# A change to a kernel

A Trainium2 kernel in raw Bass. Each change is traced through the code before it is run; then its result is given, and at the end why.

## The inputs

From the reference program:

~~~python
kernel_name = 'mk_adj_resnorm_d2_adj_256_1ca573'
~~~

The reference program's inputs, by name, type and shape:

~~~text
x: float32 [8, 2048, 256]
adj: float32 [8, 2048, 2048]
L0_gnn_weight: float32 [256, 256]
L0_gnn_bias: float32 [256]
L1_gnn_epsilon: float32 []
L1_gnn_W1: float32 [256, 1024]
L1_gnn_b1: float32 [1024]
L1_gnn_rms_weight: float32 [1024]
L1_gnn_W2: float32 [1024, 256]
L1_gnn_b2: float32 [256]
~~~

## The kernel

This version passes the check below. Parts that the changes do not touch are left out, as marked.

~~~python
from contextlib import ExitStack
import concourse.bass as bass
from concourse import mybir
F32 = mybir.dt.float32
F32R = mybir.dt.float32r
ALU = mybir.AluOpType
ACT = mybir.ActivationFunctionType
P = 128
QUADS = 4
QP = P // QUADS
LN_EPS = 1e-5
DEG_EPS = 1e-5
# ... lines 13 to 15 left out
def build(nc, x, adj, w0, bias0, eps, w1, b1, rms_w, w2, b2, y):
    B, N, D = x.shape
    H = w1.shape[1]
    NT = N // P
    CH = 512
    NJ = N // CH
    TPC = CH // P
    DK = D // P
    HK = H // P
    QW = N // QUADS
    UT = 2
    UPC = NT // UT
    UNITS = 2 * NJ * UPC
    RING = 3
    assert D == 256 and QW == CH and UPC == 8 and TPC == QUADS and DK == 2
    adj_rows = adj.rearrange("b (Q k a) (q f) -> b k q a Q f", Q=QUADS, a=QP, q=QUADS)
    adj_nodes = adj.rearrange("b (q t c) m -> b t q c m", q=QUADS, c=QP)
# ... lines 33 to 39 stand in the diff
            return both.enter_context(nc.sbuf_tensor(name, shape, dt))
        def keep_sem(name):
            return both.enter_context(nc.semaphore(name))
        ident = keep("ident", [P, P])
        at_offset = nc.sbuf_base
        at = keep("at", [P, NT, N])
        def in_at(name, shape, block, dt=F32):
# ... lines 47 to 53 stand in the diff
        sum_rows = keep("sum_rows", [P, N])
        agg_offset = nc.sbuf_base
        agg = keep("agg", [P, 2, DK, CH], F32R)
# ... lines 57 to 63 stand in the diff
        shared = locals()
        aggregate(nc, shared)
        dense(nc, shared)
SHIFTS = (9, 25)
POOL_UNITS = ((1, 4, 7), (1, 3), (3,), (2, 5), (1, 3, 7), (2, 6), (2, 6), (1, 3, 6))
DVE_SUMS = (13,)
PART_TILES = 8
FOLD_AT = (7, 0)
# ... lines 72 to 76 left out
        (7, 1): [8], (7, 2): [9], (7, 4): [10], (7, 5): [11], (8, 1): [12], (8, 2): [13], (8, 5): [14], (8, 6): [15]}
ROWS_AT = {(4, 6): [0], (5, 0): [1], (5, 1): [2], (5, 2): [3], (5, 3): [4], (5, 5): [5], (5, 6): [6], (6, 2): [7],
           (6, 3): [8], (6, 5): [9], (6, 6): [10], (7, 0): [11], (7, 1): [12], (7, 2): [13], (7, 3): [15], (7, 7): [14]}
X_PAIR_AT = {(7, p): [p] for p in range(8)}
X_FEAT_AT = {(7, 5): [0], (7, 6): [1], (7, 7): [2], (8, 0): [3], (8, 1): [4], (8, 2): [5], (8, 3): [6], (8, 4): [7]}
X1_FEAT_AT = {(3, 4): [0], (3, 5): [1], (3, 6): [2], (3, 7): [3], (4, 2): [4], (4, 3): [5], (4, 7): [6, 7]}
def aggregate(nc, g):
    B, N, D, NT, CH, NJ, TPC, DK, UT, UPC, UNITS, RING = (
# ... lines 85 to 92 stand in the diff
    CPB = 2 * NJ
    LU = NJ * UPC
    XS = 4
    X1S = 2 * TPC
    PAIRS = NT // UT
    assert (UNITS + len(SHIFTS)) % RING == 0
    with ExitStack() as ctx:
        def sb(name, shape, dt=F32):
            return ctx.enter_context(nc.sbuf_tensor(name, shape, dt))
        def sem(name):
            return ctx.enter_context(nc.semaphore(name))
        feat_offset = nc.sbuf_base
        feat = sb("feat", [P, NT, 2, D], F32R)
        unit_hi = sb("unit_hi", [P, RING, UT * CH], F32R)
        unit_lo = sb("unit_lo", [P, RING, UT * CH], F32R)
        w0s = sb("w0s", [P, DK, 2, D], F32R)
        fold = sb("fold", [P, P])
        bias = sb("bias", [P, D])
        eps_sb = sb("eps_sb", [P, 1])
        third = sb("third", [P, QUADS, CH])
        x_in = third[:, 0:2, :].rearrange("p q (s d) -> p (q s) d", d=D)
        y_lo = third[:, 2, :].rearrange("p (s d) -> p s d", d=D)
        part = sb("part", [P, NT, QUADS])
        sums = sb("sums", [P, NT])
        deg = sb("deg", [P, NT])
        dinv = sb("dinv", [P, NT])
        minus_half = sb("minus_half", [P, NT])
        wait_here = sb("wait_here", [P, 1])
        ln_eps = sb("ln_eps", [P, TPC])
        stats = sb("stats", [P, 6])
        mean_var = sb("mean_var", [P, TPC, 2])
        var_eps = sb("var_eps", [P, TPC])
        rstd = sb("rstd", [P, TPC])
        w0_in = sum_rows[:, 0:DK * D].rearrange("p (k d) -> p k d", d=D)
        w1_in = x1[:, :, :].rearrange("p (k i) n -> p k (i n)", k=DK)
        w2_in = sum_rows[:, :].rearrange("p (h d) -> p h d", d=D)
        agg_ps = [[psum[2 * s + ob] for ob in range(DK)] for s in range(2)]
        y_ps = psum[4:8]
        fold_ps = psum[7]
        feat_rows = [nc.alloc_sbuf_tensor_at(f"feat_rows{i}", [P, QUADS, CH], F32,
                                             offset=feat_offset + i * QUADS * CH * 4)[:, :, :] for i in range(4)]
        feat_x = nc.alloc_sbuf_tensor_at("feat_x", [P, NT, 2, D], F32, offset=feat_offset)
        places = [third[:, :, :], x1_rows[:, :, :], agg_rows[:, :, :], *feat_rows,
                  sum_rows[:, :].rearrange("p (q f) -> p q f", q=QUADS)]
        THIRD, X1_PLACE, AGG_PLACE, FEAT_PLACE, SUM_PLACE = 0, 1, 2, 3, 7
        FIRST_PLACES = [3, 4, 5, 6, 0, 1, 2, 3, 4, 5, 6, 0, 1, 2, 0, 1]
# ... lines 139 to 156 left out
        hi_ready = sem("hi_ready")
        dve_lo = sem("dve_lo")
        pool_lo = sem("pool_lo")
        unit_free = sem("unit_free")
        feat_hi = sem("feat_hi")
        feat_lo = sem("feat_lo")
        agg_hi = sem("agg_hi")
        agg_lo = sem("agg_lo")
# ... lines 165 to 179 left out
        def over_batches(eng, body):
            with eng.Fori(0, last_batch) as b:
# ... lines 182 to 187 left out
        def at_unit(c, u):
            j = c % NJ
            return at[:, UT * u:UT * u + UT, j * CH:(j + 1) * CH]
# ... lines 191 to 197 left out
        def wait_lo(eng, b, n):
            p = pool_units(n)
            if n - p:
                eng.wait_ge(dve_lo, b * (UNITS - POOL_TOTAL) + n - p)
            if p:
                eng.wait_ge(pool_lo, b * POOL_TOTAL + p)
# ... lines 204 to 255 left out
        def _(sp):
            sp.dma_start(w0_in, g["w0"].rearrange("(k p) d -> p k d", p=P)).then_inc(consts_in, 16)
            sp.dma_start(bias[:, :], g["bias0"].to_broadcast([P, D])).then_inc(consts_in, 16)
            sp.dma_start(eps_sb[:, :], g["eps"].to_broadcast([P, 1])).then_inc(consts_in, 16)
            with nc.allow_non_contiguous_dma(reason="a hidden unit's bias and weight go to its partition"):
                sp.dma_start(b1_sb[:, :], g["b1"].rearrange("(h p) -> p h", p=P)).then_inc(consts_in, 16)
                sp.dma_start(rms_sb[:, :], g["rms_w"].rearrange("(h p) -> p h", p=P)).then_inc(consts_in, 16)
            def wait_all(*waits):
                values = [v if isinstance(v, int) else sp.to_reg(v) for _, v in waits]
                for (semaphore, _), value in zip(waits, values):
                    sp.wait_ge(semaphore, value)
            def load_rows(b, k, first, *waits):
                rows = [adj_rows[b, k, q] for q in range(QUADS)]
                wait_all(*waits)
                for q in range(QUADS):
                    sp.dma_start(rows_view(k, first)[QP * q:QP * (q + 1), :, :], rows[q])\
# ... lines 272 to 278 left out
            def load_later(b, k):
# ... lines 280 to 283 left out
                elif before is not None:
                    load_rows(b + 1, k, False, (transposed, (b + 1) * NT + before + 1))
                elif s == THIRD:
                    load_rows(b + 1, k, False, (summed, (b + 1) * NT + 1))
                elif s == SUM_PLACE:
# ... lines 289 to 292 left out
            def load_x_pair(b, p, *waits):
                src = [x_pairs[b, q][:, UT * p:UT * (p + 1), :] for q in range(QUADS)]
                wait_all(*waits)
                for q in range(QUADS):
                    dst = feat_x[QP * q:QP * (q + 1), UT * p:UT * (p + 1), 1, :]
                    sp.dma_start(dst, src[q]).then_inc(x_pair_in[p], 16)
            def load_x(b, t):
                src = [x_rows[b, t, q] for q in range(QUADS)]
# ... lines 301 to 304 left out
                for q in range(QUADS):
                    sp.dma_start(x_in[QP * q:QP * (q + 1), t % XS, :], src[q]).then_inc(x_loaded[t % XS], 16)
            def store_x1(b, j):
                dst = x1_scratch[b * NJ + j]
                src = x1[:, TPC * (j % 2):TPC * (j % 2 + 1), :].rearrange("p t d -> p (t d)")
                sp.wait_ge(x1_ready, b * NT + TPC * (j + 1))
                sp.dma_start(dst, src).then_inc(x1_stored[j % 2], 16)
            for k in range(NT):
                load_first(k)
                if k + 1 == FEATS_FREE:
                    for p in range(PAIRS):
                        s = FEAT_PLACE + p // 2
                        used = max(n for n in range(NT) if FIRST_PLACES[n] == s)
                        load_x_pair(0, p, (act_summed, used + 1), (transposed, used + 1))
            def body(b, is_last):
                if not is_last:
                    sp.to_reg(b * (N * D) * 4)
                for c in range(1, CPB + 1):
                    for u in range(UPC):
# ... lines 324 to 333 left out
                        for p in X_PAIR_AT.get((c, u), []):
                            load_x_pair(b + 1, p, (unit_free, b * UNITS + (CPB - 1) * UPC + p + 1 + RING))
                        for k in ROWS_AT.get((c, u), []):
                            load_later(b, k)
                if is_last:
                    load_for_dense()
            def load_for_dense():
                sp.wait_ge(x1_stored[0], B * (NJ // 2) * 16)
                sp.wait_ge(x1_stored[1], B * (NJ // 2) * 16)
                sp.wait_ge(feat_lo, B * 2 * NT)
                sp.wait_ge(transposed, B * NT)
# ... lines 345 to 353 stand in the diff
                sp.wait_ge(stored, B * NJ // 2 * 16)
        @block.scalar
        def _(act):
            def sum_first(k):
                if k in DVE_SUMS:
                    return
                act.wait_ge(*rows_here(0, k, True))
# ... lines 361 to 363 left out
                for q in range(QUADS):
                    last = act.activation(y_ps[q][:, :], rows_view(k, True)[:, q, :], ACT.Copy,
                                          accum_out=part[:, k, q:q + 1])
                last.then_inc(act_summed, 1)
            def sum_part(b, k):
                act.wait_ge(*rows_here(b + 1, k, False))
                act.wait_ge(act_summed, ACT_TILES + b * PART_TILES + k)
                for q in range(QUADS):
                    last = act.activation(y_ps[q][:, :], rows_view(k, False)[:, q, :], ACT.Copy,
                                          accum_out=part[:, k, q:q + 1])
                last.then_inc(act_summed, 1)
            def load_nodes(b, t):
# ... lines 376 to 381 left out
                for q in range(QUADS):
                    act.dma_start(sum_rows[QP * q:QP * (q + 1), :], rows[q]).then_inc(sum_rows_in, 16)
            def sum_nodes(b, t):
                act.wait_ge(sum_rows_in, (b * NODE_TILES + t - PART_TILES + 1) * 16 * QUADS)
                act.activation(sum_rows[:, :], sum_rows[:, :], ACT.Copy, accum_out=sums[:, t:t + 1])\
# ... lines 387 to 393 left out
            def split_x1(b, t):
                act.wait_ge(unit_free, b * UNITS + LU - UPC + t // UT + 1 + RING)
                act.wait_ge(x1_ready, b * NT + t + 1)
                act.copy(feat[:, t, 0, :], x1[:, t % X1S, :]).then_inc(feat_hi, 1)
            def split_unit(b, c, u):
                if c < NJ and u == 0:
                    act.wait_ge(transposed, b * NT + TPC * (c + 1))
                if c >= NJ and u == 0:
                    act.wait_ge(eps_added, b * NT + TPC * (c - NJ + 1))
                act.wait_ge(unit_free, b * UNITS + RING + units_before(c * UPC + u))
                act.copy(ring_view(unit_hi, c, u), at_unit(c, u)).then_inc(hi_ready, 1)
            def split_agg(b, c):
# ... lines 406 to 423 stand in the diff
                act.wait_ge(y_ready, b * NT + t + 1)
# ... lines 425 to 431 stand in the diff
                sum_first(k)
            for p in range(3):
                for t in range(UT * p, UT * (p + 1)):
                    split_x(0, t)
            def unit(b, c, u):
                for p in X_FEAT_AT.get((c, u), []) if c == CPB else []:
                    for t in range(UT * p, UT * (p + 1)):
                        split_x(b, t)
                split_unit(b, c % CPB, u)
            for u in range(UPC):
                unit(0, CPB, u)
            def body(b, is_last):
                for c in range(1, CPB):
                    for u in range(UPC):
                        if u == 2:
                            split_agg(b, c - 1)
# ... lines 448 to 465 left out
                        elif c == CPB - 1 and u == 2:
                            act.wait_ge(w_in, 2 * 16)
                            wait_lo(act, b, LU + (NJ - 1) * UPC + 2)
                            act.copy(w1s[:, 0, :, :], w1_in).then_inc(w_hi, 1)
                            act.copy(w2s[:, :, 0, :], w2_in).then_inc(w_hi, 1)
                if is_last:
                    split_agg(b, CPB - 1)
                    store_agg(b, CPB - 1)
                    return
                for u in range(UPC):
                    if u == 2:
                        split_agg(b, CPB - 1)
                    if u == 3:
                        store_agg(b, CPB - 1)
                    unit(b + 1, CPB, u)
            over_batches(act, body)
        @block.gpsimd
        def _(pool):
# ... lines 484 to 486 left out
            pool.memset(ident[:, :], 0.0).then_inc(pool_consts, 1)
            pool.wait_ge(pool_consts, 2)
            pool.affine_select(out=ident[:, :], in_=ident[:, :], compare_op=ALU.not_equal, fill=1.0, base=0,
# ... lines 490 to 496 left out
            def split_unit(b, c, u):
                pool.wait_ge(hi_ready, b * UNITS + c * UPC + u + 1)
                pool.tensor_tensor(ring_view(unit_lo, c, u), at_unit(c, u),
                                   ring_view(unit_hi, c, u).bitcast(F32), ALU.subtract).then_inc(pool_lo, 1)
# ... lines 501 to 515 left out
            def body(b, is_last):
                for c in range(1, CPB):
# ... lines 518 to 531 left out
        def _(dve):
            dve.sem_inc(summed, 1)
            dve.sem_inc(y_used, 2)
            dve.sem_inc(agg_lo, 2)
            def transpose_rows(b, k, first):
                dve.wait_ge(*rows_here(b, k, first))
                src = rows_view(k, first).rearrange("p q (t c) -> p q t c", c=QP)
                dst = at[:, :, k * P:(k + 1) * P].rearrange("p t (q a) -> p q t a", a=QP)
                dve.transpose(dst, src).then_inc(transposed, 1)
# ... lines 541 to 546 left out
            def split_x(b, t):
                dve.wait_ge(feat_hi, b * 2 * NT + t + 1)
                dve.scalar_tensor_tensor(feat[:, t, 1, :], feat_x[:, t, 1, :], dinv[:, t:t + 1],
                                         feat[:, t, 0, :].bitcast(F32), op0=ALU.mult, op1=ALU.subtract)\
                    .then_inc(feat_lo, 1)
            def split_x1(b, t):
                dve.wait_ge(feat_hi, b * 2 * NT + NT + t + 1)
                dve.tensor_tensor(feat[:, t, 1, :], x1[:, t % X1S, :], feat[:, t, 0, :].bitcast(F32), ALU.subtract)\
                    .then_inc(feat_lo, 1)
            def split_unit(b, c, u):
# ... lines 557 to 559 left out
                dve.tensor_tensor(ring_view(unit_lo, c, u), at_unit(c, u),
                                  ring_view(unit_hi, c, u).bitcast(F32), ALU.subtract).then_inc(dve_lo, 1)
            def find_deg(b, tiles):
                dve.wait_ge(sums_folded, b + 1)
                folded = fold_ps[:, 0:tiles * QUADS].rearrange("p (t q) -> p t q", q=QUADS)
                for q in range(QUADS):
                    rows = slice(q * QP, (q + 1) * QP)
                    last = dve.tensor_scalar(deg[rows, 0:tiles], folded[rows, :, q], DEG_EPS, None, op0=ALU.add)
                if tiles < NT:
                    dve.wait_ge(node_summed, b * NODE_TILES)
# ... lines 570 to 576 stand in the diff
                last.then_inc(agg_lo, 1)
            dve.wait_ge(w0_hi, 1)
            dve.tensor_tensor(w0s[:, :, 1, :], w0_in, w0s[:, :, 0, :].bitcast(F32), ALU.subtract)\
                .then_inc(w0_ready, 1)
            for k in range(NT):
                sum_first(k)
                transpose_rows(0, k, True)
            find_deg(0, NT)
# ... lines 585 to 587 left out
            def unit(b, c, u):
# ... lines 589 to 591 left out
                split_unit(b, c % CPB, u)
            for u in range(UPC):
                unit(0, CPB, u)
            def body(b, is_last):
                def add_up(t):
# ... lines 597 to 603 left out
                    x1_t = x1[:, t % X1S, :]
# ... lines 605 to 614 left out
                    last = dve.bn_aggr(mean_var[:, t % TPC, :], stats[:, :])
                    if t % TPC == TPC - 1:
                        last.then_inc(var_ready, 1)
                def normalise(j):
                    dve.wait_ge(rstd_ready, b * NJ + j + 1)
                    for i in range(TPC):
                        t = TPC * j + i
                        dve.tensor_scalar(x1[:, t % X1S, :], x1[:, t % X1S, :], mean_var[:, i, 0:1], rstd[:, i:i + 1],
                                          op0=ALU.subtract, op1=ALU.mult).then_inc(x1_ready, 1)
                def add_eps(j):
                    wait_lo(dve, b, UPC * (j + 1))
                    for t in range(TPC * j, TPC * (j + 1)):
                        diag = at[:, t, t * P:(t + 1) * P]
                        dve.scalar_tensor_tensor(diag, ident[:, :], eps_sb[:, 0:1], diag, op0=ALU.mult,
# ... lines 629 to 633 left out
                for c in range(1, CPB):
                    for u in range(UPC):
                        if c <= NJ and u == 3:
                            add_eps(c - 1)
                        if u == 2:
                            split_agg(b, c - 1)
# ... lines 640 to 655 left out
                        elif c == CPB - 1 and u == 4:
                            dve.wait_ge(w_hi, 1)
                            dve.tensor_tensor(w1s[:, 1, :, :], w1_in, w1s[:, 0, :, :].bitcast(F32), ALU.subtract)\
                                .then_inc(w_ready, 1)
                            dve.wait_ge(w_hi, 2)
                            dve.tensor_tensor(w2s[:, :, 1, :], w2_in, w2s[:, :, 0, :].bitcast(F32), ALU.subtract)\
                                .then_inc(w_ready, 1)
                if is_last:
                    split_agg(b, CPB - 1)
                    return
                for u in range(UPC):
                    if u == 2:
                        split_agg(b, CPB - 1)
                    unit(b + 1, CPB, u)
                    for k in T_AT.get((CPB, u), []):
# ... lines 671 to 673 left out
        def _(pe):
            pe.sem_inc(unit_free, RING)
# ... lines 676 to 683 left out
            def body(b, is_last):
                def times_w(j):
                    pe.wait_ge(agg_lo, b * CPB + j + 3)
# ... lines 687 to 689 left out
                    for i in range(TPC):
                        cols = slice(i * P, (i + 1) * P)
                        for k in range(DK):
                            pe.matmul(y_ps[i][:, :], agg[:, 0, k, cols], w0s[:, k, :, :].rearrange("p h d -> p (h d)"),
                                      start=(k == 0), stop=False)
                            last = pe.matmul(y_ps[i][:, 0:D], agg[:, 1, k, cols], w0s[:, k, 0, :],
                                             start=False, stop=(k == DK - 1))
                        last.then_inc(y_ready, 1)
                for c in range(CPB):
                    for u in range(UPC):
# ... lines 700 to 704 left out
                        if u == 0:
                            pe.wait_ge(agg_lo, b * CPB + c + 1)
# ... lines 707 to 714 left out
                        for tt in range(UT):
                            t = UT * u + tt
                            for ob in range(DK):
                                out = agg_ps[c % 2][ob][:, :]
                                f_hi = feat[:, t, 0, ob * P:(ob + 1) * P]
                                f_lo = feat[:, t, 1, ob * P:(ob + 1) * P]
                                pe.matmul(out, f_hi, hi[:, tt, :], start=(t == 0), stop=False)
                                pe.matmul(out, f_hi, lo[:, tt, :], start=False, stop=False)
                                last = pe.matmul(out, f_lo, hi[:, tt, :], start=False, stop=(t == NT - 1))
                        last.then_inc(unit_free, 1)
            over_batches(pe, body)
# ... lines 726 to 733 stand in the diff
        def sb(name, shape, dt=F32):
            return ctx.enter_context(nc.sbuf_tensor(name, shape, dt))
        def sem(name):
            return ctx.enter_context(nc.semaphore(name))
        b2_sb = sb("b2_sb", [P, D])
        ones = sb("ones", [P, P])
        minus_half4 = sb("minus_half4", [P, TPC])
        wait_here2 = sb("wait_here2", [P, 1])
        ln_eps4 = sb("ln_eps4", [P, TPC])
        x1_in = sb("x1_in", [P, 2, TPC, D])
# ... lines 744 to 750 stand in the diff
        out = sb("out", [P, 2, TPC, D])
        bstats = sb("bstats", [P, TPC, 6])
        mv = sb("mv", [P, TPC, 2])
        vare = sb("vare", [P, TPC])
        rstd2 = sb("rstd2", [P, TPC])
        h_ps = psum[0:2]
        o_ps = psum[2:6]
        sq_ps = psum[6]
        r_ps = psum[7]
        last_ps = [*h_ps, sq_ps, r_ps]
        b2_in = sem("b2_in")
# ... lines 762 to 767 stand in the diff
        sq_summed = sem("sq_summed")
        mean_ready = sem("mean_ready")
        rms_ready = sem("rms_ready")
        r_spread = sem("r_spread")
        z_ready = sem("z_ready")
        act_ready = sem("act_ready")
        shi_ready = sem("shi_ready")
# ... lines 775 to 782 left out
        rstd2_ready = sem("rstd2_ready")
        out_ready = sem("out_ready")
        out_stored = [sem(f"out_stored{s}") for s in range(2)]
        block = ctx.enter_context(nc.Block())
        def wait(eng, semaphore, value):
            if not isinstance(value, int) or value > 0:
                eng.wait_ge(semaphore, value)
# ... lines 790 to 802 stand in the diff
            return last_ps if isinstance(m, int) and NJ * m + o == NC - 1 else o_ps
        def there(m, o, back):
            if isinstance(m, int):
                return 0 <= NJ * m + o - back < NC
            return True
        def used(m, o):
            return m * (NJ // 2) + o // 2
        @block.sync
        def _(sp):
# ... lines 812 to 826 stand in the diff
                                 x1_scratch[NJ * m + o - 2]).then_inc(x1_here[o % 2], 16)
                if there(m, o, 3):
                    b, j = (m, o - 3) if o >= 3 else (m - 1, o - 3 + NJ)
                    wait(sp, out_ready, (NJ * m + o - 3) * TPC + TPC)
                    for q in range(QUADS):
                        sp.dma_start(y_rows[b, q][:, TPC * j:TPC * (j + 1), :],
                                     out[QP * q:QP * (q + 1), (o - 3) % 2, :, :])\
                            .then_inc(out_stored[(o - 3) % 2], 16)
            over_steps(sp, step)
            for s in range(2):
# ... lines 837 to 842 stand in the diff
                act.wait_ge(z_ready, n + 1)
                act.activation(cur, cur, ACT.Silu, scale=rms_sb[:, h:h + 1]).then_inc(act_ready, 1)
# ... lines 845 to 850 stand in the diff
                    return
                act.wait_ge(h_ready, i * HK + h + 1)
                if h == 0:
                    wait(act, sq_summed, i - 1)
                    if isinstance(m, int) and i == FILL:
                        act.wait_ge(squared, FILL * HK)
                else:
                    wait(act, sq_added, (i - 1) * (HK - 1) + h)
                dst = sq[:, h, :] if h else sum_sq[:, o % 2, :]
# ... lines 860 to 865 stand in the diff
                        wait(act, slo_ready, (i - 2) * HK + h + 1)
                        act.activation(hid[:, o % 2, h, :], h_ps[h % 2][:, :], ACT.Identity,
                                       bias=b1_sb[:, h:h + 1]).then_inc(h_ready, 1)
                        if h:
                            square(m, o, h - 1)
                    square(m, o, HK - 1)
                if there(m, o, 1):
                    for h in range(HK):
                        activate(m, o - 1, h)
            over_steps(act, step)
        @block.gpsimd
        def _(pool):
# ... lines 878 to 882 left out
            def add_square(m, o, h):
                i = NJ * m + o
                pool.wait_ge(squared, i * HK + h + 1)
                wait(pool, sq_added, i * (HK - 1) + h - 1)
                pool.tensor_tensor(sum_sq[:, o % 2, :], sum_sq[:, o % 2, :], sq[:, h, :], ALU.add)\
                    .then_inc(sq_added, 1)
            def step(m, o):
                i = NJ * m + o
                if there(m, o, 1):
                    pool.wait_ge(mean_ready, i)
                    pool.tensor_tensor(rms_inv[:, :], mean_sq[:, :], minus_half4[:, :], ALU.pow).then_inc(rms_ready, 1)
                if there(m, o, 0):
                    for h in (1, 2):
                        add_square(m, o, h)
                if there(m, o, 3):
                    pool.wait_ge(o_var, i - 2)
                    pool.tensor_tensor(vare[:, :], mv[:, :, 1], ln_eps4[:, :], ALU.add).then_inc(vare_ready, 1)
                    pool.wait_ge(vare_ready, i - 2)
                    pool.tensor_tensor(rstd2[:, :], vare[:, :], minus_half4[:, :], ALU.pow).then_inc(rstd2_ready, 1)
                if there(m, o, 0):
                    for h in range(3, HK):
                        add_square(m, o, h)
                if there(m, o, 2):
                    p = o % 2
                    pool.wait_ge(x1_here[p], (used(m, o - 2) + 1) * 16)
                    for t in range(TPC):
                        pool.tensor_tensor(x1_in[:, p, t, :], x1_in[:, p, t, :], b2_sb[:, :], ALU.add)\
                            .then_inc(x1_biased, 1)
            over_steps(pool, step)
        @block.vector
        def _(dve):
# ... lines 914 to 918 left out
            def square(m, o, blocks):
                i = NJ * m + o
                if isinstance(m, int) and i < FILL:
                    for h in blocks:
                        dve.wait_ge(h_ready, i * HK + h + 1)
                        cur = hid[:, o % 2, h, :]
                        dst = sq[:, h, :] if h else sum_sq[:, o % 2, :]
# ... lines 926 to 931 stand in the diff
                    .then_inc(slo_ready, 1)
            def add_up(m, o, t):
                n = (NJ * m + o) * TPC + t
                v = out[:, o % 2, t, :]
                bank = product_banks(m, o)[t]
                if t == 0:
                    dve.wait_ge(w2_done, (NJ * m + o + 1) * HK)
                    wait(dve, out_stored[o % 2], used(m, o) * TPC * 16)
# ... lines 940 to 942 left out
                dve.tensor_tensor(v, v, bank[:, D:2 * D], ALU.add).then_inc(o_read, 1)
                dve.wait_ge(o_read, n + 1)
                dve.bn_stats(bstats[:, t, :], v).then_inc(o_stats, 1)
                dve.wait_ge(o_stats, n + 1)
                dve.memset(wait_here2[:, :], 0.0)
                last = dve.bn_aggr(mv[:, t, :], bstats[:, t, :])
                if t == TPC - 1:
# ... lines 950 to 955 stand in the diff
                    dve.wait_ge(sq_summed, i)
                    dve.tensor_scalar(mean_sq[:, :], sq_ps[:, 0:TPC], 1.0 / H, RMS_EPS, op0=ALU.mult,
                                      op1=ALU.add).then_inc(mean_ready, 1)
                if there(m, o, 3):
                    add_up(m, o - 3, 1)
                square(m, o, range(0, 2))
                if there(m, o, 3):
                    add_up(m, o - 3, 2)
                    add_up(m, o - 3, 3)
                square(m, o, range(2, 5))
                if there(m, o, 1):
                    for h in range(2):
                        scale(m, o - 1, h)
                square(m, o, range(5, HK))
                if there(m, o, 3):
                    dve.wait_ge(rstd2_ready, i - 2)
                    for t in range(TPC):
                        v = out[:, (o - 3) % 2, t, :]
                        dve.tensor_scalar(v, v, mv[:, t, 0:1], rstd2[:, t:t + 1], op0=ALU.subtract,
                                          op1=ALU.mult).then_inc(out_ready, 1)
                if there(m, o, 1):
                    for h in range(2, HK):
                        scale(m, o - 1, h)
                        split(m, o - 1, h - 2)
                    for h in (HK - 2, HK - 1):
                        split(m, o - 1, h)
            over_steps(dve, step)
        @block.tensor
        def _(pe):
            pe.wait_ge(ones_set, 3)
            def sum_squares(m, o):
                i = NJ * m + o
                pe.wait_ge(sq_added, (i + 1) * (HK - 1))
                wait(pe, mean_ready, i)
                for t in range(TPC):
                    last = pe.matmul(sq_ps[:, t:t + 1], sum_sq[:, o % 2, t * P:(t + 1) * P], ones[:, 0:1],
                                     start=True, stop=True)
                last.then_inc(sq_summed, 1)
            def spread_rms(m, o):
                i = NJ * m + o
                pe.wait_ge(rms_ready, i + 1)
                wait(pe, z_ready, i * HK)
                for t in range(TPC):
                    last = pe.matmul(r_ps[:, t * P:(t + 1) * P], rms_inv[:, t:t + 1].to_broadcast([P, P]), ident[:, :],
                                     start=True, stop=True)
                last.then_inc(r_spread, 1)
# ... lines 1002 to 1008 stand in the diff
                    a_lo = agg_in[:, o % 2, 1, :, :]
                if there(m, o, 0):
                    for h in range(HK):
                        wait(pe, h_ready, i * HK + h - 1)
                        bank = h_ps[h % 2][:, :]
                        cols = slice(h * P, (h + 1) * P)
                        for k in range(DK):
                            pe.matmul(bank, w1s[:, 0, k, cols], a_hi[:, k, :], start=(k == 0), stop=False)
                            pe.matmul(bank, w1s[:, 0, k, cols], a_lo[:, k, :], start=False, stop=False)
                            last = pe.matmul(bank, w1s[:, 1, k, cols], a_hi[:, k, :], start=False, stop=(k == DK - 1))
                        last.then_inc(h_done, 1)
                        if there(m, o, 1) and h == 1:
                            sum_squares(m, o - 1)
                        if there(m, o, 1) and h == 5:
                            spread_rms(m, o - 1)
                if there(m, o, 1) and not there(m, o, 0):
                    sum_squares(m, o - 1)
                if there(m, o, 2):
                    banks = product_banks(m, o - 2)
                    if isinstance(m, int) and i == 2:
                        pe.wait_ge(w_ready, 2)
                    if banks is last_ps:
                        pe.wait_ge(h_ready, NC * HK)
                        pe.wait_ge(mean_ready, NC)
                        pe.wait_ge(z_ready, NC * HK)
                    for h in range(HK):
                        pe.wait_ge(slo_ready, (i - 2) * HK + h + 1)
                        for t in range(TPC):
                            if h == 0 and banks is o_ps:
                                wait(pe, o_read, (i - 3) * TPC + t + 1)
                            cols = slice(t * P, (t + 1) * P)
                            pe.matmul(banks[t][:, :], s_hi[:, h, cols], w2s[:, h, :, :].rearrange("p s d -> p (s d)"),
                                      start=(h == 0), stop=False)
                            last = pe.matmul(banks[t][:, 0:D], s_lo[:, h, cols], w2s[:, h, 0, :],
                                             start=False, stop=(h == HK - 1))
                        last.then_inc(w2_done, 1)
                        if h == TAIL_SPREAD and not there(m, o, 0) and there(m, o, 1):
                            spread_rms(m, o - 1)
            over_steps(pe, step)
_OUT = ((8, 2048, 256), "float32")
def kernel(x, adj, L0_gnn_weight, L0_gnn_bias, L1_gnn_epsilon, L1_gnn_W1, L1_gnn_b1, L1_gnn_rms_weight, L1_gnn_W2,
# ... lines 1050 to 1066 left out
    args = {n: nc.dram_tensor(n, a.shape, mybir.dt.from_np(a.dtype), kind="ExternalInput").ap()
            for n, a in arrays.items()}
    y = nc.dram_tensor("y", _OUT[0], F32, kind="ExternalOutput").ap()
# ... lines 1070 to 1072 left out
~~~

## The check

Each version is built for the chip and then run in the instruction-level simulator with its race detector on. The run must end, and the outputs must be finite and agree with the reference within bounds. A version can fail by a data race, a semaphore race, a deadlock, NaN or inf, wrong values, a read of memory that it has not written, or a refusal by the build. The simulator fills memory that was never written with NaN and refuses most reads of bytes that still belong to an earlier tile.

## Change 1, to the kernel above

~~~diff
--- before.py
+++ after.py
@@ -33,7 +33,7 @@
     x_rows = x.rearrange("b (q t c) d -> b t q c d", q=QUADS, c=QP)
     x_pairs = x.rearrange("b (q t c) d -> b q c t d", q=QUADS, c=QP)
     y_rows = y.rearrange("b (q t c) d -> b q c t d", q=QUADS, c=QP)
-    agg_scratch = nc.dram_tensor("agg_scratch", [B * NJ, P, 2 * DK * CH], F32)
+    agg_scratch = nc.dram_tensor("agg_scratch", [B * NJ, P, DK * CH], F32)
     x1_scratch = nc.dram_tensor("x1_scratch", [B * NJ, P, TPC * D], F32)
     with ExitStack() as both:
         def keep(name, shape, dt=F32):
@@ -47,7 +47,8 @@
             return nc.alloc_sbuf_tensor_at(name, shape, dt, offset=at_offset + block * N * 4)
         w1s = in_at("w1s", [P, 2, DK, H], 0, F32R)
         w2s = in_at("w2s", [P, HK, 2, D], 2, F32R)
-        agg_in = in_at("agg_in", [P, 2, 2, DK, CH], 4, F32R)
+        agg_raw = in_at("agg_raw", [P, 2, DK, CH], 4)
+        agg_in = in_at("agg_in", [P, 2, 2, DK, CH], 14, F32R)
         x1_offset = nc.sbuf_base
         x1 = keep("x1", [P, 2 * TPC, D])
         x1_rows = nc.alloc_sbuf_tensor_at("x1_rows", [P, QUADS, CH], F32, offset=x1_offset)
@@ -57,7 +58,7 @@
         agg_rows = nc.alloc_sbuf_tensor_at("agg_rows", [P, QUADS, CH], F32, offset=agg_offset)
         b1_sb = keep("b1_sb", [P, HK])
         rms_sb = keep("rms_sb", [P, HK])
-        agg_stored = keep_sem("agg_stored")
+        agg_stored = [keep_sem(f"agg_stored{p}") for p in range(2)]
         agg_here = [keep_sem(f"agg_here{s}") for s in range(2)]
         w_ready = keep_sem("w_ready")
         psum = [both.enter_context(nc.psum_tensor(f"bank{i}", [P, CH], F32)) for i in range(8)]
@@ -85,8 +86,8 @@
         g[k] for k in ("B", "N", "D", "NT", "CH", "NJ", "TPC", "DK", "UT", "UPC", "UNITS", "RING"))
     adj_rows, adj_nodes, x_rows, x_pairs, agg_scratch, x1_scratch = (
         g[k] for k in ("adj_rows", "adj_nodes", "x_rows", "x_pairs", "agg_scratch", "x1_scratch"))
-    ident, psum, at, w1s, w2s, x1, x1_rows, sum_rows, agg_in, agg, agg_rows = (
-        g[k] for k in ("ident", "psum", "at", "w1s", "w2s", "x1", "x1_rows", "sum_rows", "agg_in", "agg", "agg_rows"))
+    ident, psum, at, w1s, w2s, x1, x1_rows, sum_rows, agg_raw, agg, agg_rows = (
+        g[k] for k in ("ident", "psum", "at", "w1s", "w2s", "x1", "x1_rows", "sum_rows", "agg_raw", "agg", "agg_rows"))
     b1_sb, rms_sb, agg_stored, agg_here, w_ready = (
         g[k] for k in ("b1_sb", "rms_sb", "agg_stored", "agg_here", "w_ready"))
     last_batch = B - 1
@@ -345,9 +346,10 @@
                 sp.dma_start(w1_in, g["w1"].rearrange("(k p) h -> p k h", p=P)).then_inc(w_in, 16)
                 sp.dma_start(w2_in, g["w2"].rearrange("(h p) d -> p h d", p=P)).then_inc(w_in, 16)
                 wait_lo(sp, last_batch, LU + (NJ - 1) * UPC + 3)
-                sp.wait_ge(agg_stored, 3 * 16)
+                for stored in agg_stored:
+                    sp.wait_ge(stored, 2 * 16)
                 for i in range(2):
-                    sp.dma_start(agg_in[:, i, :, :, :].bitcast(F32).rearrange("p h k n -> p (h k n)"), agg_scratch[i])\
+                    sp.dma_start(agg_raw[:, i, :, :].rearrange("p k n -> p (k n)"), agg_scratch[i])\
                         .then_inc(agg_here[i], 16)
             over_batches(sp, body)
             for stored in x1_stored:
@@ -406,18 +408,23 @@
                 act.wait_ge(unit_free, b * UNITS + UPC * (c + 1) + RING)
                 if c == 0:
                     act.wait_ge(transposed, NT)
-                    act.wait_ge(agg_stored, (b * NJ + 1) * 16)
+                    for p in range(2):
+                        act.wait_ge(agg_stored[p], (b * (NJ // 2) + 1) * 16)
                 elif c <= NJ:
                     act.wait_ge(y_ready, b * NT + TPC * c)
-                else:
-                    act.wait_ge(agg_stored, (b * NJ + (c - NJ) + 1) * 16)
+                elif c > NJ + 1:
+                    act.wait_ge(agg_stored[c % 2], (b * (NJ // 2) + (c - NJ) // 2 + 1) * 16)
                 for ob in range(DK):
-                    last = act.copy(agg[:, 0, ob, :], agg_ps[c % 2][ob][:, :])
-                last.then_inc(agg_hi, 1)
+                    if c < NJ:
+                        last = act.copy(agg[:, 0, ob, :], agg_ps[c % 2][ob][:, :])
+                    else:
+                        last = act.copy(agg_rows[:, DK * (c % 2) + ob, :], agg_ps[c % 2][ob][:, :])
+                last.then_inc(agg_hi if c < NJ else agg_lo, 1)
             def store_agg(b, c):
                 act.wait_ge(agg_lo, b * CPB + c + 3)
                 act.dma_start(agg_scratch[b * NJ + (c - NJ)],
-                              agg[:, :, :, :].bitcast(F32).rearrange("p h k n -> p (h k n)")).then_inc(agg_stored, 16)
+                              agg_rows[:, DK * (c % 2):DK * (c % 2 + 1), :].rearrange("p k n -> p (k n)"))\
+                    .then_inc(agg_stored[c % 2], 16)
             def scale_y(b, t):
                 if t == 0:
                     act.wait_ge(transposed, (b + 1) * NT)
@@ -425,7 +432,8 @@
                 act.wait_ge(y_used, b * NT + t + 1)
                 act.activation(y_lo[:, t % 2, :], y_ps[t % TPC][:, D:2 * D], ACT.Copy,
                                scale=dinv[:, t:t + 1]).then_inc(ylo_ready, 1)
-            act.sem_inc(agg_stored, 16)
+            for stored in agg_stored:
+                act.sem_inc(stored, 16)
             act.wait_ge(consts_in, 5 * 16)
             act.copy(w0s[:, :, 0, :], w0_in).then_inc(w0_hi, 1)
             for k in range(NT):
@@ -570,7 +578,9 @@
                     last = dve.tensor_scalar(deg[:, tiles:NT], sums[:, tiles:NT], DEG_EPS, None, op0=ALU.add)
                 last.then_inc(deg_ready, 1)
             def split_agg(b, c):
-                dve.wait_ge(agg_hi, b * CPB + c + 1)
+                if c >= NJ:
+                    return
+                dve.wait_ge(agg_hi, b * NJ + c + 1)
                 for ob in range(DK):
                     last = dve.tensor_tensor(agg[:, 1, ob, :], agg_ps[c % 2][ob][:, :],
                                              agg[:, 0, ob, :].bitcast(F32), ALU.subtract)
@@ -726,8 +736,8 @@
 def dense(nc, g):
     B, D, H, CH, NJ, TPC, DK, HK = (g[k] for k in ("B", "D", "H", "CH", "NJ", "TPC", "DK", "HK"))
     agg_scratch, x1_scratch, y_rows = g["agg_scratch"], g["x1_scratch"], g["y_rows"]
-    ident, psum, in_at, w1s, w2s, agg_in, b1_sb, rms_sb, agg_stored, agg_here, w_ready = (
-        g[k] for k in ("ident", "psum", "in_at", "w1s", "w2s", "agg_in", "b1_sb", "rms_sb", "agg_stored", "agg_here",
+    ident, psum, in_at, w1s, w2s, agg_in, agg_raw, b1_sb, rms_sb, agg_stored, agg_here, w_ready = (
+        g[k] for k in ("ident", "psum", "in_at", "w1s", "w2s", "agg_in", "agg_raw", "b1_sb", "rms_sb", "agg_stored", "agg_here",
                        "w_ready"))
     NC = B * NJ
     with ExitStack() as ctx:
@@ -744,7 +754,7 @@
         hid = in_at("hid", [P, 2, HK, CH], 10)
         s_hi = in_at("s_hi", [P, HK, CH], 6, F32R)
         s_lo = in_at("s_lo", [P, HK, CH], 8, F32R)
-        sq = in_at("sq", [P, HK, CH], 14)
+        sq = sb("sq", [P, HK, CH])
         sum_sq = sb("sum_sq", [P, 2, CH])
         mean_sq = sb("mean_sq", [P, TPC])
         rms_inv = sb("rms_inv", [P, TPC])
@@ -762,6 +772,8 @@
         ones_set = sem("ones_set")
         x1_here = [sem(f"x1_here{s}") for s in range(2)]
         h_done = sem("h_done")
+        ahi_ready = sem("ahi_ready")
+        agg_split = sem("agg_split")
         h_ready = sem("h_ready")
         squared = sem("squared")
         sq_added = sem("sq_added")
@@ -790,13 +802,12 @@
         def over_steps(eng, step):
             for o in range(NJ):
                 step(0, o)
-            if B > 2:
-                with eng.Fori(1, B) as m:
-                    for o in range(NJ):
-                        step(m, o)
-            elif B == 2:
+            assert B > 2
+            with eng.Fori(1, B - 1) as m:
                 for o in range(NJ):
-                    step(1, o)
+                    step(m, o)
+            for o in range(NJ):
+                step(B - 1, o)
             for o in range(3):
                 step(B, o)
         def product_banks(m, o):
@@ -812,15 +823,16 @@
             sp.dma_start(b2_sb[:, :], g["b2"].to_broadcast([P, D])).then_inc(b2_in, 16)
             def load_agg(m, o):
                 src = agg_scratch[NJ * m + o]
-                waits = (agg_stored, (NJ * m + o + 2) * 16), (h_done, (NJ * m + o - 1) * HK)
+                waits = (agg_stored[o % 2], (used(m, o) + 2) * 16), (agg_split, NJ * m + o - 1)
                 values = [v if isinstance(v, int) else sp.to_reg(v) for _, v in waits]
                 for (semaphore, _), value in zip(waits, values):
                     wait(sp, semaphore, value)
-                sp.dma_start(agg_in[:, o % 2, :, :, :].bitcast(F32).rearrange("p h k n -> p (h k n)"),
-                             src).then_inc(agg_here[o % 2], 16)
+                sp.dma_start(agg_raw[:, o % 2, :, :].rearrange("p k n -> p (k n)"), src).then_inc(agg_here[o % 2], 16)
             def step(m, o):
-                if there(m, o, 0) and not (isinstance(m, int) and m == 0 and o < 2):
-                    load_agg(m, o)
+                if there(m, o, -2) and o < 2:
+                    load_agg(m, o + 2)
+                elif there(m, o, -2):
+                    load_agg(m + 1, o - 2)
                 if there(m, o, 2):
                     wait(sp, half_added, (NJ * m + o - 3) * TPC)
                     sp.dma_start(x1_in[:, o % 2, :, :].rearrange("p t d -> p (t d)"),
@@ -837,6 +849,10 @@
                 sp.wait_ge(out_stored[s], NC // 2 * TPC * 16)
         @block.scalar
         def _(act):
+            def split_agg(m, o):
+                act.wait_ge(agg_here[o % 2], (used(m, o) + 1) * 16)
+                wait(act, h_done, (NJ * m + o - 1) * HK)
+                act.copy(agg_in[:, o % 2, 0, :, :], agg_raw[:, o % 2, :, :]).then_inc(ahi_ready, 1)
             def activate(m, o, h):
                 n = (NJ * m + o) * HK + h
                 cur = hid[:, o % 2, h, :]
@@ -845,6 +861,7 @@
                 act.wait_ge(act_ready, n + 1)
                 wait(act, w2_done, n - HK + 1)
                 act.copy(s_hi[:, h, :], cur).then_inc(shi_ready, 1)
+            split_agg(0, 0)
             def square(m, o, h):
                 i = NJ * m + o
                 if isinstance(m, int) and i < FILL:
@@ -860,6 +877,8 @@
                 act.activation(dst, hid[:, o % 2, h, :], ACT.Square).then_inc(squared, 1)
             def step(m, o):
                 i = NJ * m + o
+                if there(m, o, -1):
+                    split_agg(*((m, o + 1) if o + 1 < NJ else (m + 1, 0)))
                 if there(m, o, 0):
                     for h in range(HK):
                         act.wait_ge(h_done, i * HK + h + 1)
@@ -926,6 +945,11 @@
                         if h:
                             wait(dve, sq_added, (i - 1) * (HK - 1) + h)
                         dve.tensor_tensor(dst, cur, cur, ALU.mult).then_inc(squared, 1)
+            def split_agg(m, o):
+                dve.wait_ge(ahi_ready, NJ * m + o + 1)
+                dve.tensor_tensor(agg_in[:, o % 2, 1, :, :], agg_raw[:, o % 2, :, :],
+                                  agg_in[:, o % 2, 0, :, :].bitcast(F32), ALU.subtract).then_inc(agg_split, 1)
+            split_agg(0, 0)
             def split(m, o, h):
                 dve.wait_ge(shi_ready, (NJ * m + o) * HK + h + 1)
                 dve.tensor_tensor(s_lo[:, h, :], hid[:, o % 2, h, :], s_hi[:, h, :].bitcast(F32), ALU.subtract)\
@@ -950,6 +974,8 @@
                     last.then_inc(o_var, 1)
             def step(m, o):
                 i = NJ * m + o
+                if there(m, o, -1):
+                    split_agg(*((m, o + 1) if o + 1 < NJ else (m + 1, 0)))
                 if there(m, o, 3):
                     add_up(m, o - 3, 0)
                 if there(m, o, 1):
@@ -1002,7 +1028,7 @@
             def step(m, o):
                 i = NJ * m + o
                 if there(m, o, 0):
-                    pe.wait_ge(agg_here[o % 2], (used(m, o) + 1) * 16)
+                    pe.wait_ge(agg_split, i + 1)
                     if isinstance(m, int) and m == 0 and o == 0:
                         pe.wait_ge(w_ready, 1)
                     a_hi = agg_in[:, o % 2, 0, :, :]
~~~

### Trace

1. The hunks, in order.
- `agg_scratch` rows shrink to `DK * CH`.
- `agg_raw` (F32) takes `at` block 4, and `agg_in` moves to block 14.
- `agg_stored` becomes two semaphores, and `aggregate` unpacks `agg_raw`.
- The dense preload reads into `agg_raw`.
- ACT `split_agg` copies chunks c >= NJ to halves of `agg_rows` and increments `agg_lo`; `store_agg` stores a half.
- The initial `sem_inc` covers both semaphores.
- DVE `split_agg` returns for c >= NJ and counts `agg_hi` by NJ.
- In dense: `sq` becomes a stack tensor; `ahi_ready` and `agg_split` are new; the last batch is peeled; SP loads two chunks ahead; ACT and DVE split; PE waits on `agg_split`.

2. Space. B=8, N=2048, NT=16, NJ=4, DK=2, HK=8, CPB=8. One `at` block is 8 KiB.
- `w1s` takes blocks 0-1, `w2s` 2-3, `agg_raw` (2*2*512*4 = 8 KiB) 4, `s_hi` 6-7, `s_lo` 8-9, `hid` 10-13, `agg_in` (16 KiB) 14-15. Nothing overlaps once `sq` leaves 14.
- `sq` adds 16 KiB to dense. Its stack (about 40 KiB) replaces that of aggregate, where `feat`, `unit_hi` and `unit_lo` alone take 56 KiB. It fits.

3. Do two engines on `agg_lo` make a semaphore race? DVE gives 2 at the start and one per c=0..3; ACT gives one per c=4..7.
- ACT's c=4 copy waits `y_ready >= b*NT + 16`. PE reaches that after `times_w(3)`, whose wait is `agg_lo >= b*8 + 6`, exactly DVE's c=3 increment. So ACT's first increment follows DVE's last.
- In the next batch, DVE's c=0 increment follows `agg_hi`, from an ACT copy that waited for both `agg_stored` semaphores. Those stores were issued after `agg_lo >= b*8 + c + 3`, c=7 included.
- The increments are totally ordered. PE's wait `b*CPB + c + 1` still means chunk c-2 left its banks.

4. `agg_hi` now gains four per batch. DVE waits `b*4 + c + 1`: 1..4 in batch 0, 5..8 in batch 1. This matches.

5. Halves of `agg_rows`. It aliases `agg`: half 0 is `agg[:, 0]`, half 1 is `agg[:, 1]`.
- c=4 waits for all PE reads of `agg` by `y_ready`. DVE's reads and writes come before that through `agg_lo`.
- c=5 has no `y_ready` or `agg_stored` wait of its own, yet it follows c=4 on ACT's strict FIFO, past the same `y_ready`. Its half was last stored in the previous batch, which c=0 awaited.
- c=6 waits `agg_stored[0] >= (2b+2)*16`: the initial increment, 2b older stores and chunk 4's. c=7 does the same on index 1 for chunk 5.
- c=0 waits `(2b+1)*16` on both, so every older store has finished reading. No two stores on one semaphore are in flight together. The Trainium skill's DMA page warns that intermediate counts of two DMAs sharing a semaphore say nothing about which has landed; here each of these ACT waits is for a full count with nothing later issued.

6. Removed transitive orders.
- DVE no longer waits `agg_hi` at c >= 4. Could its transposes into `at` overtake Pool's lo reads? Tile 8 goes at (7, 1) and tile 12 at (8, 1), both before the u == 2 call. The old wait did not cover Pool's unit (6, 6) or (7, 6) there, so it was not what protected them. The deciding wait is in left-out lines.
- ACT's `agg_lo` wait no longer implies DVE progress. Could `sum_part` write `y_ps` while `add_up` reads it? A `THIRD` load waits `(summed, (b + 1) * NT + 1)`, all sums of batch b. Which place tile 0 uses is left out; the printed lines show no gap.

7. Preload. Scratch row 0 is chunk 4 and row 1 is chunk 5, each the second count on its semaphore, so `2 * 16` is right. `wait_lo(... + 3)` frees units 0..2 of the last chunk, blocks 0..5; `agg_raw` is in block 4. Shapes are 1024 floats on both sides.

8. Block 14, written early by ACT's `split_agg(0, 0)`. ACT writes columns 0..1023 of `at[:, 14]`, last read in chunks 4 and 5. DVE writes 1024..2047, whose lo readers for unit 7 in chunks 6 and 7 are DVE itself (`POOL_UNITS` lists (2, 6) and (1, 3, 6)); ACT's last `split_agg` of aggregate has waited `unit_free` for all of PE's units, which follow every hi and lo part, and DVE's write follows `ahi_ready`. It is safe even apart from a boundary between the blocks.

9. Dense loads by hand.
- SP step(0,0) loads n=2, with `agg_stored[0] >= (1+2)*16`: initial, row 0, row 2. It also waits `agg_split >= 1`, so chunk 0's raw slot was read by ACT (through `ahi_ready`) and DVE. The step with o=2 loads n=4 after `agg_split >= 3`.
- Middle, m=3, o=3: load n=17 into slot 1, after `agg_split >= 16`, i.e. chunk 15 split.
- Last: m=7, o=1 gives 31. At o=2, `there` tests 32 < 32 and is false. The loop now ends at m=6, where o=3 gives 29, in range. Without peeling, `there` would be True for symbolic m=7; that is why `Fori(1, B - 1)` is there.

10. Splits. ACT for n waits `agg_here[n%2] >= (used+1)*16` and `h_done >= (n-1)*8`, PE done with chunk n-2, the same `agg_in` slot. DVE follows `ahi_ready >= n+1`, so its lo write is covered too. PE waits `agg_split >= i+1`, so both halves exist. Step (7,3) splits nothing; n=0 is split ahead and each step i splits i+1, 32 in all. ACT copy to F32R and DVE subtraction on SBUF inputs at partition 0 are legal.

11. Could this hang? ACT step i first needs load i+1, issued in SP step i-1 after `agg_split >= i` (DVE step i-2), and behind SP step i-2's `out_ready` (DVE step i-2). `h_done >= i*8` comes from PE step i-1. All point to earlier steps. At the start `split_agg(0, 0)` needs only the preload. No cycle.

12. Peeled m=7: `product_banks` compares with 31, and chunk 31 is still reached from m=8; the `FILL` tests see i >= 28. Values: hi plus lo is taken from the same fp32 sum as before, so results should agree.

13. Weighing. No fault follows from the printed lines. The riskiest new access is ACT's c=5 write to `agg_rows` half 1 without a `y_ready` wait of its own, closed by the c=4 `y_ready` wait ahead of it on the queue. The remaining doubt is the lost DVE-to-ACT ordering, resting partly on left-out lines. The forecast is a pass.

Verdict before the run: it passes the check (chance of passing: 80 in 100).

### Result

The version passed the check. It also gave the right result on a Trainium2 chip.

## Why change 1 passed

A near version failed with a data race:

~~~text
RaceCondition: Single-core race (core 0)
READ(at) without proper synchronization with prior op WRITE(agg_raw_52) that updates agg_here1 to 16, but this READ only waited on agg_here1 >= 0. The prior op is SDMA packets on HWDGE queue of SP (qSPDynamicHW) engines 0,1,2,3,4,5,6,7,8,9,10,11,12,13,14,15 (#1320 on engine 0).
Prior Instruction I-1294 :  SP DMACopy out=[dt.float32@agg_raw_52_set+1024:[[2048, 128], [1, 1024]]] in=[dt.float32@agg_scratch_set+131072:[[1024, 128], [1, 1024]]] queue=qSPDynamicHW mode=Copy oob_is_err=True cce_op=AluOpType.bypass single_packet=False ant_dge_precooked=True  update:S[agg_here1]+=16
[cut]
~~~

From that version to this one:

~~~diff
--- before.py
+++ after.py
@@ -48,6 +48,6 @@
         w1s = in_at("w1s", [P, 2, DK, H], 0, F32R)
         w2s = in_at("w2s", [P, HK, 2, D], 2, F32R)
-        agg_in = in_at("agg_in", [P, 2, 2, DK, CH], 4, F32R)
-        agg_raw = in_at("agg_raw", [P, 2, DK, CH], 14)
+        agg_raw = in_at("agg_raw", [P, 2, DK, CH], 4)
+        agg_in = in_at("agg_in", [P, 2, 2, DK, CH], 14, F32R)
         x1_offset = nc.sbuf_base
         x1 = keep("x1", [P, 2 * TPC, D])
~~~

`agg_raw` is filled by SP DMAs while aggregate is still splitting units of `at`, so its placement inside `at` is the fragile point. SP first runs `wait_lo(sp, last_batch, LU + (NJ - 1) * UPC + 3)`: 32 + 24 + 3 = 59 of 64 lo parts, that is units 0 to 2 of the last chunk, tiles 0 to 5. Lo parts follow the hi copies, so both reads of those tiles are over.

Passing, `in_at("agg_raw", ..., 4)` fills exactly block 4 (8 KiB), which belongs to unit 2.

The near version put it at block 14, which unit 7 reads. I-1294 writes `agg_raw_52_set+1024` from scratch offset 131072, row 1, so it covers columns 1024 to 2047 of block 14. Columns 1536 to 2047 are still to be read by the last chunk's unit 7. The reader is cut from the message; it is likely that unit's hi copy or lo subtraction.

`agg_in` can stand at block 14 because ACT and DVE write it in dense, behind ACT's last `unit_free` wait of aggregate, which follows every hi and lo part, with DVE behind `ahi_ready`.

The deciding rule comes from the code and the message: a DMA into an aliased block must be ordered after every reader of the bytes it writes.

The trace in hindsight. The forecast was right. Step 7 decided it: `+ 3` frees blocks 0 to 5 and `agg_raw` is in block 4; the near run confirms that this placement matters. Step 8 closes the other half, `agg_in` in block 14. Step 13 ranked the c=5 write to `agg_rows` as riskiest, while the near run shows the preload's block to be a live hazard.

Step 6 rested on left-out lines for the transposes and for tile 0's place, and tested only tiles 8 and 12. Step 8 relied on the left-out indexing of `POOL_UNITS`. The pass with the race detector on settles these doubts for the simulator; the chip run shows a right result only for that run.

To carry over. When a buffer aliased onto a live tensor moves, or its writer changes from an engine to an early DMA, work out which blocks it covers and compare them with the last reader that the DMA's wait counts.
